# A change to a kernel

A Trainium2 kernel in Tile for eight cores. Each change is traced through the code before it is run; then its result is given, and at the end why.

## The inputs

From the reference program:

~~~python
kernel_name = 'mk_adaln_d2_jaxref_r8_6ee58f'
~~~

The reference program's inputs, by name, type and shape, before any split over the cores:

~~~text
L0_attn_x_bld: bfloat16 [32, 256, 128]
L0_attn_Wq: bfloat16 [128, 16, 64]
L0_attn_Wkv_down: bfloat16 [128, 32]
L0_attn_Wk_up: bfloat16 [32, 16, 64]
L0_attn_Wv_up: bfloat16 [32, 16, 64]
L0_attn_Wout: bfloat16 [16, 64, 128]
L0_ffn_sg_w: bfloat16 [256, 128]
L0_ffn_su_w: bfloat16 [256, 128]
L0_ffn_sd_w: bfloat16 [128, 256]
L0_ffn_router_w: bfloat16 [8, 128]
L0_ffn_routing_bias: bfloat16 [8]
L0_ffn_wg: bfloat16 [8, 256, 128]
L0_ffn_wu: bfloat16 [8, 256, 128]
L0_ffn_wd: bfloat16 [8, 128, 256]
L0_c: bfloat16 [32, 128]
L0_wmod: bfloat16 [128, 768]
L1_attn_W_z: bfloat16 [128, 128]
L1_attn_W_params: bfloat16 [96, 128]
L1_attn_conv_w: bfloat16 [128, 1, 4]
L1_attn_W_dt: bfloat16 [128, 64]
L1_attn_b_dt: bfloat16 [128]
L1_attn_A_log: bfloat16 [128, 16]
L1_attn_D: bfloat16 [128]
L1_attn_W_out: bfloat16 [128, 128]
L1_ffn_W_r: bfloat16 [128, 128]
L1_ffn_W_k: bfloat16 [128, 128]
L1_ffn_W_v: bfloat16 [128, 128]
L1_ffn_mu_r: bfloat16 [128]
L1_ffn_mu_k: bfloat16 [128]
L1_c: bfloat16 [32, 128]
L1_wmod: bfloat16 [128, 768]
~~~

## The kernel

This version passes the check below.

~~~python
import contextlib
import math
import concourse.bass as bass
import concourse.tile as tile
from concourse import mybir
F32, F16, BF16 = mybir.dt.float32, mybir.dt.float16, mybir.dt.bfloat16
AF = mybir.ActivationFunctionType
ALU = mybir.AluOpType
AX = mybir.AxisListType
NB = 4
T = 256
NT = NB * T
ALL = [list(range(8))]
LIMIT = 75.0
def input_shard_spec():
    b = ("core_a", "core_b", "hbm")
    return {
        "L0_attn_x_bld": (b, None, None),
        "L0_c": (b, None),
        "L1_c": (b, None),
    }
def kernel(tc, ins, outs):
    nc = tc.nc
    ins = {k: v[:] for k, v in ins.items()}
    out = outs[0][:]
    V, S, G, PE, SP = nc.vector, nc.scalar, nc.gpsimd, nc.tensor, nc.sync
    with tc.tile_pool(name="const", bufs=1) as cp, \
         tc.tile_pool(name="work", bufs=2) as wp, \
         tc.tile_pool(name="ps1", bufs=2, space=bass.MemoryType.PSUM) as p1, \
         tc.tile_pool(name="ps2", bufs=2, space=bass.MemoryType.PSUM) as p2, \
         tc.tile_pool(name="psa", bufs=2, space=bass.MemoryType.PSUM) as pa, \
         tc.tile_pool(name="dram", bufs=1, space=bass.MemoryType.DRAM) as dp:
        p1state = {"n": 0, "only": None}
        def ps1(dt=F32):
            p1state["n"] += 1
            tag = p1state["only"] or "AB" + str(p1state["n"] % 2)
            return p1.tile([128, 512 if dt == F32 else 1024], dt, name="ps1", tag=tag, bufs=1)
        def psden():
            return p1.tile([128, 512], F32, name="psden", tag="AB1", bufs=1)
        def ps2(dt=F32):
            return p2.tile([128, 2, 512 if dt == F32 else 1024], dt, name="ps2", tag="ps2")
        def psa(dt=F32):
            return pa.tile([128, 512], dt, name="psa", tag="psa")
        def ct(shape, dt, name):
            return cp.tile(shape, dt, name=name)
        cT = ct([128, 8], BF16, "cT")
        xb = ct([128, 8, 128], BF16, "xb")
        xsrc = ins["L0_attn_x_bld"].rearrange("b (p t) d -> p b (t d)", t=2)
        xv = xb[:].rearrange("p (b t) d -> p b (t d)", t=2)
        with nc.allow_non_contiguous_dma(reason="tiny"):
            S.dma_start(out=cT[:, 0:4], in_=ins["L0_c"].rearrange("b d -> d b"))
            S.dma_start(out=cT[:, 4:8], in_=ins["L1_c"].rearrange("b d -> d b"))
        S.dma_start(out=xv[:, 0:2], in_=xsrc[:, 0:2])
        tc.keep_in_program_order(S.preload_act_table_set("natural_log_exp_and_others"))
        wkvd = ct([128, 32], BF16, "wkvd")
        wmod = [ct([128, 768], BF16, "wmod0"), ct([128, 768], BF16, "wmod1")]
        G.dma_start(out=wmod[0][:], in_=ins["L0_wmod"])
        G.dma_start(out=wmod[1][:], in_=ins["L1_wmod"])
        wout = ct([128, 8, 128], BF16, "wout")
        G.dma_start(out=wout[:], in_=ins["L0_attn_Wout"].rearrange("(g two) k o -> (two k) g o", two=2))
        def tr(name, src, shape):
            t = ct(shape, BF16, name)
            SP.dma_start_transpose(out=t[:], in_=src)
            return t
        wkT = tr("wkT", ins["L0_attn_Wk_up"].rearrange("c h k -> c (h k)"), [128, 8, 32])
        wqT = tr("wqT", ins["L0_attn_Wq"].rearrange("d h k -> d (h k)"), [128, 8, 128])
        SP.dma_start(out=wkvd[:], in_=ins["L0_attn_Wkv_down"])
        SP.dma_start(out=xv[:, 2:4], in_=xsrc[:, 2:4])
        wvT = tr("wvT", ins["L0_attn_Wv_up"].rearrange("c h k -> c (h k)"), [128, 8, 32])
        rwT = ct([128, 8], BF16, "rwT")
        rbias = ct([128, 8], BF16, "rbias")
        cw = ct([128, 4], BF16, "cw")
        wdt = ct([128, 64], BF16, "wdt")
        vecs = ct([128, 4], BF16, "vecs")
        alog = ct([128, 16], BF16, "alog")
        sgT = tr("sgT", ins["L0_ffn_sg_w"], [128, 256])
        suT = tr("suT", ins["L0_ffn_su_w"], [128, 256])
        sdT = tr("sdT", ins["L0_ffn_sd_w"], [128, 2, 128])
        with nc.allow_non_contiguous_dma(reason="tiny"):
            SP.dma_start(out=rwT[:], in_=ins["L0_ffn_router_w"].rearrange("e d -> d e"))
            SP.dma_start(out=rbias[:], in_=ins["L0_ffn_routing_bias"].partition_broadcast(128))
        wgT = tr("wgT", ins["L0_ffn_wg"].rearrange("e i h -> (e i) h"), [128, 2048])
        wuT = tr("wuT", ins["L0_ffn_wu"].rearrange("e i h -> (e i) h"), [128, 2048])
        wdT = tr("wdT", ins["L0_ffn_wd"].rearrange("e h i -> (e h) i"), [128, 2, 1024])
        with nc.allow_non_contiguous_dma(reason="tiny"):
            SP.dma_start(out=cw[:], in_=ins["L1_attn_conv_w"].rearrange("e o k -> e (o k)"))
            SP.dma_start(out=wdt[:], in_=ins["L1_attn_W_dt"])
            SP.dma_start(out=alog[:], in_=ins["L1_attn_A_log"])
            for i, k in enumerate(("L1_attn_b_dt", "L1_attn_D", "L1_ffn_mu_r", "L1_ffn_mu_k")):
                SP.dma_start(out=vecs[:, i:i + 1], in_=ins[k].rearrange("(d o) -> d o", o=1))
        wzT = tr("wzT", ins["L1_attn_W_z"], [128, 128])
        wpT = tr("wpT", ins["L1_attn_W_params"], [128, 96])
        woT = tr("woT", ins["L1_attn_W_out"], [128, 128])
        wrT = tr("wrT", ins["L1_ffn_W_r"], [128, 128])
        wkkT = tr("wkkT", ins["L1_ffn_W_k"], [128, 128])
        wvvT = tr("wvvT", ins["L1_ffn_W_v"], [128, 128])
        idf = ct([128, 128], F32, "idf")
        V.memset(idf[:], 0.0)
        G.affine_select(out=idf[:], in_=idf[:], compare_op=ALU.not_equal, fill=1.0, base=0,
                        pattern=[[-1, 128]], channel_multiplier=1)
        idh = ct([128, 128], F16, "idh")
        V.memset(idh[:], 0.0)
        G.affine_select(out=idh[:], in_=idh[:], compare_op=ALU.not_equal, fill=1.0, base=0,
                        pattern=[[-1, 128]], channel_multiplier=1)
        oh = ct([128, 4, 32], BF16, "oh")
        V.memset(oh[:], 0.0)
        V.memset(oh[:, 0, 8:32], 1.0)
        for g in range(4):
            V.memset(oh[:, g, g:g + 5:4], 1.0)
        sel = ct([128, 4, 4, 32], BF16, "sel")
        G.memset(sel[:], 0.0)
        for o in (0, -4):
            G.affine_select(out=sel[:], in_=sel[:], compare_op=ALU.not_equal, fill=1.0, base=o,
                            pattern=[[-1, 4], [-32, 4], [0, 32]], channel_multiplier=1)
        nlo = ct([128, 1], F32, "nlo")
        nlo16 = ct([128, 4, 4], F32, "nlo16")
        G.memset(nlo16[:], 0.0)
        G.affine_select(out=nlo16[:], in_=nlo16[:], compare_op=ALU.not_equal, fill=1.0, base=0,
                        pattern=[[-1, 4], [-32, 4]], channel_multiplier=1)
        V.reduce_sum(out=nlo[:], in_=nlo16[:].rearrange("p a b -> p (a b)"), axis=AX.X)
        V.tensor_scalar_add(out=nlo[:], in0=nlo[:], scalar1=-1.0)
        ebase = ct([128, 8], F32, "ebase")
        V.memset(ebase[:], math.e)
        mhalf = ct([128, 4], F32, "mhalf")
        V.memset(mhalf[:], -0.5)
        cf = ct([128, 8], F32, "cf")
        V.tensor_copy(out=cf[:], in_=cT[:])
        th = ct([128, 8], F32, "th")
        S.activation(out=th[:], in_=cf[:], func=AF.Exp, scale=-1.0)
        sc = ct([128, 8], F32, "sc")
        V.tensor_scalar_add(out=th[:], in0=th[:], scalar1=1.0)
        V.reciprocal(out=th[:], in_=th[:])
        V.tensor_tensor(out=sc[:], in0=cf[:], in1=th[:], op=ALU.mult)
        sc3 = ct([128, 2, 3, 4], BF16, "sc3")
        scv = sc[:].rearrange("p (l b) -> p l b", l=2)
        for k in range(3):
            V.tensor_copy(out=sc3[:, :, k, :], in_=scv)
            if k < 2:
                V.tensor_tensor(out=scv, in0=scv, in1=sc3[:, :, k, :], op=ALU.subtract)
        mod = ct([128, 2, 6, 4], F32, "mod")
        pm = ps1()
        for l in range(2):
            for j in range(6):
                o = (l * 6 + j) * 12
                PE.matmul(pm[:, o:o + 12], lhsT=wmod[l][:, j * 128:(j + 1) * 128],
                          rhs=sc3[:, l].rearrange("p k b -> p (k b)"), start=True, stop=True)
        V.reduce_sum(out=mod[:].rearrange("p l j b -> p (l j) b"), in_=pm[:, 0:144].rearrange("p (lj k b) -> p lj b k", k=3, b=4), axis=AX.X)
        modv = mod[:].rearrange("p l (h j) b -> p j (l h) b", j=3)
        V.tensor_scalar_add(out=modv[:, 1], in0=modv[:, 1], scalar1=1.0)
        gate = ct([128, 4, 4, 128], F32, "gate")
        def gates():
            sg = ct([128, 4, 4], F32, "sg")
            V.tensor_scalar(out=sg[:], in0=modv[:, 2], scalar1=0.0, scalar2=2.0, op0=ALU.is_ge, op1=ALU.mult)
            V.tensor_scalar_add(out=sg[:], in0=sg[:], scalar1=-1.0)
            V.tensor_tensor(out=modv[:, 2], in0=modv[:, 2], in1=sg[:], op=ALU.mult)
            V.tensor_scalar_max(out=modv[:, 2], in0=modv[:, 2], scalar1=0.25)
            V.tensor_tensor(out=modv[:, 2], in0=modv[:, 2], in1=sg[:], op=ALU.mult)
            gm = ct([128, 4, 4], F32, "gm")
            gscr = dp.tile([4, 4, 128], F32, name="gscr")
            V.tensor_copy(out=gm[:], in_=modv[:, 2])
            V.tensor_scalar_mul(out=gm[:, 3], in0=gm[:, 3], scalar1=0.5)
            with nc.allow_non_contiguous_dma(reason="tiny"):
                SP.dma_start(out=gscr[:].rearrange("g b d -> d (g b)"), in_=gm[:].rearrange("p g b -> p (g b)"))
            for gi in range(4):
                SP.dma_start(out=gate[:, gi], in_=gscr[gi].partition_broadcast(128))
        wqk = ct([128, 4, 128], F16, "wqk")
        pq = ps2()
        for s_ in range(16):
            g, r = s_ // 4, s_ % 4
            o, j = 64 * (g // 2), (g % 2) * 4 + r
            PE.matmul(pq[:, g // 2, (s_ % 8) * 32:(s_ % 8) * 32 + 32], lhsT=wqT[o:o + 64, j, :], rhs=wkT[o:o + 64, j, :],
                      start=True, stop=True)
        S.mul(out=wqk[:].rearrange("p (a g) m -> p a (g m)", a=2), in_=pq[:, :, 0:256], mul=0.125)
        wkv4 = ct([128, 4, 32], BF16, "wkv4")
        G.tensor_copy(out=wkv4[:], in_=wkvd[:].unsqueeze(1).broadcast_to([128, 4, 32]))
        w2 = ct([128, 4, 128], F16, "w2")
        def make_w2():
            pw = ps2()
            for s_ in range(16):
                g, r = s_ // 4, s_ % 4
                o, j = 64 * (g // 2), (g % 2) * 4 + r
                PE.matmul(pw[32 * r:32 * r + 32, g // 2, (g % 2) * 128:(g % 2) * 128 + 128], lhsT=wvT[o:o + 64, j, :], rhs=wout[o:o + 64, j, :],
                          start=True, stop=True)
            S.copy(out=w2[:].rearrange("p (a g) m -> p a (g m)", a=2), in_=pw[:, :, 0:256])
        x = ct([128, 8, 128], F32, "x")
        epst = ct([128, 1], F32, "epst")
        V.memset(epst[:], 1e-5)
        def ln(gr, src, dt=F16, act=False, ps=ps1):
            mv = wp.tile([128, 4, 2], F32, name="mv", tag="mv")
            for t in range(4):
                st = wp.tile([128, 6], F32, name="st", tag="st", bufs=4)
                V.bn_stats(out=st[:], in_=src[:, 4 * gr + t, :])
                V.bn_aggr(out=mv[:, t, :], in_=st[:])
            rs = wp.tile([128, 4], F32, name="rs", tag="rs")
            if act:
                S.activation(out=rs[:], in_=mv[:, :, 1], func=AF.Ln, bias=epst[:, 0:1])
                S.activation(out=rs[:], in_=rs[:], func=AF.Exp, scale=-0.5)
            else:
                G.tensor_scalar(out=rs[:], in0=mv[:, :, 1], scalar1=1e-5, scalar2=None, op0=ALU.add)
                G.tensor_tensor(out=rs[:], in0=rs[:], in1=mhalf[:], op=ALU.pow)
            xn = wp.tile([128, 4, 128], dt, name="xn", tag="xn" + str(dt), bufs=1 if dt == F32 else 2)
            for t in range(4):
                V.tensor_scalar(out=xn[:, t, :], in0=src[:, 4 * gr + t, :], scalar1=mv[:, t, 0:1],
                                scalar2=rs[:, t:t + 1], op0=ALU.subtract, op1=ALU.mult)
            def trans():
                pt = ps(dt)
                for t in range(4):
                    PE.transpose(out=pt[:, t * 128:(t + 1) * 128], in_=xn[:, t, :],
                                 identity=(idf if dt == F32 else idh)[:])
                return pt[:, 0:512]
            return trans
        def nat(ap):
            return ap.rearrange("d (p t) -> d t p", t=2)
        def tp(ap):
            return ap.rearrange("d (t p) -> d t p", t=2)
        def resid(gr, gi, ps, src):
            tmp = wp.tile([128, 2, 2, 128], F32, name="tmp", tag="tmp", bufs=1)
            xs = x[:, 4 * gr:4 * gr + 4, :].rearrange("p (b t) d -> p b t d", t=2)
            V.tensor_tensor(out=tmp[:], in0=ps.rearrange("p (b t d) -> p b t d", b=2, t=2),
                            in1=gate[:, gi, 2 * gr:2 * gr + 2].unsqueeze(2).broadcast_to([128, 2, 2, 128]), op=ALU.mult)
            V.tensor_tensor(out=x[:, 4 * gr:4 * gr + 4, :], in0=src[:, 4 * gr:4 * gr + 4, :],
                            in1=tmp[:].rearrange("p b t d -> p (b t) d"), op=ALU.add)
        h1 = ct([128, NT], F16, "h1")
        qz = ct([128, 2, 8, 2, 256], BF16, "qz")
        qzv = qz[:].rearrange("p g r b d -> p (g r b d)").bitcast(F16).rearrange("p (k g c) -> p k g c", k=2, g=4)
        qT, zT = qzv[:, 0], qzv[:, 1]
        latT = ct([128, NT], F16, "latT")
        lat = ct([128, 8, 32], F16, "lat")
        def q_of(gr, g):
            c0 = gr * 512
            pq = ps2()[:, 0, :] if gr == 0 and g % 2 else ps1()[:]
            PE.matmul(pq, lhsT=wqk[:, g, :], rhs=h1[:, c0:c0 + 512], start=True, stop=True)
            if gr == 0 and g == 0:
                S.copy(out=qT[:, g, c0:c0 + 512], in_=pq)
            else:
                V.tensor_copy(out=qT[:, g, c0:c0 + 512], in_=pq)
        def qk(gr):
            tr_ = ln(gr, xb, act=True)
            yield
            pt = tr_()
            yield
            for b in (2 * gr, 2 * gr + 1):
                c0 = b * T
                if gr or b == 1:
                    V.tensor_scalar(out=nat(h1[:, c0:c0 + T]), in0=tp(pt[:, (b % 2) * T:(b % 2) * T + T]), scalar1=mod[:, 0, 1, b:b + 1],
                                    scalar2=mod[:, 0, 0, b:b + 1], op0=ALU.mult, op1=ALU.add)
                else:
                    S.activation(out=nat(h1[:, c0:c0 + T]), in_=tp(pt[:, (b % 2) * T:(b % 2) * T + T]), func=AF.Identity,
                                 scale=mod[:, 0, 1, b:b + 1], bias=mod[:, 0, 0, b:b + 1])
            yield
            c0 = gr * 512
            pl = ps1()
            PE.matmul(pl[:], lhsT=wkv4[:].rearrange("p a c -> p (a c)"), rhs=h1[:, c0:c0 + 512], start=True, stop=True)
            V.tensor_copy(out=latT[:, c0:c0 + 512], in_=pl[:])
            yield
            q_of(gr, 0)
            yield
            pl = ps1()
            for t in range(4):
                PE.matmul(pl[:, 32 * t:32 * t + 32], lhsT=h1[:, c0 + 128 * t:c0 + 128 * t + 128], rhs=wkvd[:],
                          start=True, stop=True)
            V.tensor_copy(out=lat[:, 4 * gr:4 * gr + 4, :].rearrange("p a c -> p (a c)"), in_=pl[:, 0:128])
            yield
            for g in range(1, 4):
                q_of(gr, g)
                yield
        marks = {}
        def attn_out(b):
            c0 = b * T
            po = ps1()
            for t in range(2):
                for g in range(4):
                    PE.matmul(po[:, t * 128:t * 128 + 128], lhsT=zT[:, g, c0 + t * 128:c0 + t * 128 + 128], rhs=w2[:, g, :],
                              start=(g == 0), stop=(g == 3))
                if t == 0:
                    yield
            tmp = wp.tile([128, 2, 128], F32, name="tmpa", tag="tmp", bufs=1)
            V.tensor_tensor(out=tmp[:], in0=po[:, 0:256].rearrange("p (t d) -> p t d", t=2),
                            in1=gate[:, 0, b:b + 1].broadcast_to([128, 2, 128]), op=ALU.mult)
            V.tensor_tensor(out=x[:, 2 * b:2 * b + 2, :], in0=xb[:, 2 * b:2 * b + 2, :], in1=tmp[:], op=ALU.add)
            yield
        live, zds, zus, dens = {}, {}, {}, {}
        def attn_s(h):
            i, hh = h // 2, h % 2
            b, g = i // 4, i % 4
            c0 = b * T
            ps = ps2()
            for k in range(2):
                for j in range(2):
                    r = 32 * (hh * 2 + j)
                    if k == 0:
                        PE.matmul(ps[:, j, 0:256], lhsT=latT[r:r + 32, c0:c0 + 128], rhs=qT[r:r + 32, g, c0:c0 + T], start=True, stop=True)
                    else:
                        PE.matmul(ps[:, j, 256:384], lhsT=latT[r:r + 32, c0 + 128:c0 + 256], rhs=qT[r:r + 32, g, c0 + 128:c0 + T], start=True, stop=True)
            return ps
        def attn_e(h, ps):
            pp = wp.tile([128, 2, 512], BF16, name="pp", tag="pp", bufs=6)
            marks["e"] = S.activation(out=pp[:, :, 0:384], in_=ps[:, :, 0:384], func=AF.Exp)
            dg = pp[:].rearrange("p j (k q) -> p j k q", q=256)[:, :, :, 0:128]
            marks["sel"] = G.affine_select(out=dg, in_=dg, compare_op=ALU.is_ge, fill=0.0, base=0,
                                           pattern=[[0, 2], [0, 2], [1, 128]], channel_multiplier=-1)
            live.setdefault(h // 2, []).append(pp)
        def attn_pv(i, k):
            b, g = i // 4, i % 4
            if k == 0:
                if g == 0:
                    dens[b] = psden()
                ps, o = dens[b], 0
            else:
                if g % 2 == 0:
                    zds[b] = psa()
                    PE.matmul(zds[b][:], lhsT=xb[:, 0, :], rhs=xb[:, 0:4, :], start=True, stop=True)
                ps, o = zds[b], (g % 2) * 256
            for t in range(2):
                for r in range(4):
                    lh = lat[:, 2 * b + t, :] if k else oh[:, g, :]
                    src = live[i][r // 2][:, r % 2, 0:256] if t == 0 else live[i][r // 2][:, r % 2, 256:384]
                    if k:
                        PE.matmul(ps[32 * r:32 * r + 32, o + t * 128:o + 256], lhsT=lh, rhs=src, start=(t == 0), stop=(t == 1))
                    else:
                        PE.matmul(ps[32 * r:32 * r + 32, t * 128:256], lhsT=lh, rhs=src, start=(g == 0 and t == 0), stop=(g == 3 and t == 1),
                                  skip_group_check=True)
            if k and g % 2:
                zu = wp.tile([128, 2, 256], F32, name="zu", tag="zu", bufs=3)
                marks["zu"] = V.tensor_copy(out=zu[:].rearrange("p a q -> p (a q)"), in_=ps[:])
                zus[b, g // 2] = zu
            if k:
                live.pop(i)
        def norm(b):
            c0 = b * T
            rd = wp.tile([128, 256], F32, name="rd", tag="rd", bufs=1)
            S.activation(out=rd[:], in_=dens[b][:, 0:256], func=AF.Ln)
            marks["rd"] = S.activation(out=rd[:], in_=rd[:], func=AF.Exp, scale=-1.0)
            rh = wp.tile([128, 2, 256], BF16, name="rh", tag="rh", bufs=1)
            V.tensor_copy(out=rh[:, 0], in_=rd[:])
            V.scalar_tensor_tensor(out=rh[:, 1], in0=rh[:, 0], scalar=nlo[:, 0:1], in1=rd[:], op0=ALU.mult, op1=ALU.add)
            yield
            yield
            yield
            for a in range(2):
                pr = ps1()
                for g in range(2):
                    PE.matmul(pr[:, g * 256:g * 256 + 256], lhsT=sel[:, 2 * a + g].rearrange("p r d -> p (r d)"), rhs=rh[:, 1], start=True, stop=True)
                v = lambda ap: ap.rearrange("p g (q t) -> p g t q", t=2)
                marks["z"] = V.tensor_tensor(out=zT[:, 2 * a:2 * a + 2, c0:c0 + T].rearrange("p g (t q) -> p g t q", t=2),
                                             in0=v(zus[b, a][:]), in1=v(pr[:].rearrange("p (g q) -> p g q", g=2)), op=ALU.mult)
                yield
        blk = ct([128, 4], F32, "blk")
        V.memset(blk[:], 1.0)
        G.affine_select(out=blk[:], in_=blk[:], compare_op=ALU.is_ge, fill=0.0, base=0, pattern=[[-32, 4]], channel_multiplier=1)
        G.affine_select(out=blk[:], in_=blk[:], compare_op=ALU.is_ge, fill=0.0, base=31, pattern=[[32, 4]], channel_multiplier=-1)
        aq = ct([128, 2, 4, 2], F32, "aq")
        l2m = ct([128, 8], F32, "l2m")
        flag = ct([1, 1], mybir.dt.int32, "flag")
        def bound(gr):
            c0 = gr * 512
            V.tensor_reduce(out=aq[:, gr], in_=qT[:, :, c0:c0 + 512].rearrange("p g (b t) -> p g b t", b=2), op=ALU.max, axis=AX.X,
                            apply_absolute_value=True)
            sq = wp.tile([128, 4, 32], F32, name="sq", tag="sq", bufs=1)
            lt = lat[:, 4 * gr:4 * gr + 4, :]
            V.tensor_tensor(out=sq[:], in0=lt, in1=lt, op=ALU.mult)
            V.reduce_sum(out=l2m[:, 4 * gr:4 * gr + 4], in_=sq[:], axis=AX.X)
        def bound_flag():
            aqf = aq[:].rearrange("p a g b -> p (a g b)")
            V.tensor_tensor(out=aqf, in0=aqf, in1=aqf, op=ALU.mult)
            lm = ct([128, 1], F32, "lm")
            V.reduce_max(out=lm[:], in_=l2m[:], axis=AX.X)
            pb = ps1()
            PE.matmul(pb[0:4, 0:16], lhsT=blk[:], rhs=aqf, start=True, stop=True)
            qm = ct([4, 1], F32, "qm")
            V.reduce_max(out=qm[:], in_=pb[0:4, 0:16], axis=AX.X)
            pb = ps1()
            PE.matmul(pb[0:1, 0:128], lhsT=lm[:], rhs=idf[:], start=True, stop=True)
            PE.matmul(pb[0:1, 128:132], lhsT=qm[:], rhs=idf[0:4, 0:4], start=True, stop=True)
            b2 = ct([1, 2], F32, "b2")
            V.reduce_max(out=b2[:, 0:1], in_=pb[0:1, 0:128], axis=AX.X)
            V.reduce_max(out=b2[:, 1:2], in_=pb[0:1, 128:132], axis=AX.X)
            V.tensor_tensor(out=b2[:, 0:1], in0=b2[:, 0:1], in1=b2[:, 1:2], op=ALU.mult)
            V.tensor_scalar(out=flag[:], in0=b2[:, 0:1], scalar1=LIMIT * LIMIT, scalar2=None, op0=ALU.is_le)
        def slow_attn(b, g):
            c0 = b * T
            z = psa()
            for t in range(2):
                n = 128 * (t + 1)
                sb = wp.tile([128, 4, 256], F32, name="sb", tag="sb", bufs=1)
                for a in range(2):
                    ps = ps2()
                    for j in range(2):
                        r = 32 * (2 * a + j)
                        PE.matmul(ps[:, j, 0:n], lhsT=qT[r:r + 32, g, c0 + 128 * t:c0 + 128 * t + 128], rhs=latT[r:r + 32, c0:c0 + n], start=True, stop=True)
                    V.tensor_copy(out=sb[:, 2 * a:2 * a + 2, 0:n], in_=ps[:, :, 0:n])
                dg = sb[:, :, 128 * t:128 * t + 128]
                G.affine_select(out=dg, in_=dg, compare_op=ALU.is_ge, fill=-3e38, base=0, pattern=[[0, 4], [-1, 128]], channel_multiplier=1)
                mx = wp.tile([128, 4], F32, name="mx", tag="mx", bufs=1)
                V.reduce_max(out=mx[:], in_=sb[:, :, 0:n], axis=AX.X)
                V.tensor_tensor(out=sb[:, :, 0:n], in0=sb[:, :, 0:n], in1=mx[:].unsqueeze(2).broadcast_to([128, 4, n]), op=ALU.subtract)
                S.activation(out=sb[:, :, 0:n], in_=sb[:, :, 0:n], func=AF.Exp)
                V.reduce_sum(out=mx[:], in_=sb[:, :, 0:n], axis=AX.X)
                V.reciprocal(out=mx[:], in_=mx[:])
                p16 = wp.tile([128, 4, 256], F16, name="p16", tag="sl")
                V.tensor_tensor(out=p16[:, :, 0:n], in0=sb[:, :, 0:n], in1=mx[:].unsqueeze(2).broadcast_to([128, 4, n]), op=ALU.mult)
                for k in range(t + 1):
                    pt = ps1(F16)
                    for r in range(4):
                        PE.transpose(out=pt[:, r * 128:r * 128 + 128], in_=p16[:, r, k * 128:k * 128 + 128], identity=idh[:])
                    pT = wp.tile([128, 512], F16, name="pT", tag="xe", bufs=3)
                    V.tensor_copy(out=pT[:], in_=pt[:, 0:512])
                    for r in range(4):
                        PE.matmul(z[32 * r:32 * r + 32, 128 * t:128 * t + 128], lhsT=lat[:, 2 * b + k, :], rhs=pT[:, r * 128:r * 128 + 128],
                                  start=(k == 0), stop=(k == t))
            V.tensor_copy(out=tp(zT[:, g, c0:c0 + T]), in_=nat(z[:, 0:256]))
        h2 = ct([128, NT], F16, "h2")
        wscr = dp.tile([2, 8, 512], F16, name="wscr")
        cscr = dp.tile([2, 16, 512], F16, name="cscr")
        cB = ct([128, 2, 16, 512], F16, "cB")
        rw32 = ct([128, 8], F32, "rw32")
        rb32 = ct([128, 8], F32, "rb32")
        NE = 9
        def router(gr):
            c0 = gr * 512
            tr_ = ln(gr, x, F32, act=(gr == 0))
            yield
            yield
            pt = tr_()
            yield
            h32 = wp.tile([128, 512], F32, name="h32", tag="h32", bufs=1)
            for b in (2 * gr, 2 * gr + 1):
                o = (b % 2) * T
                V.tensor_scalar(out=h32[:, o:o + T], in0=pt[:, o:o + T], scalar1=mod[:, 0, 4, b:b + 1], scalar2=mod[:, 0, 3, b:b + 1],
                                op0=ALU.mult, op1=ALU.add)
            V.tensor_copy(out=h2[:, c0:c0 + 512], in_=h32[:])
            yield
            pl = ps1()
            for t in range(4):
                PE.matmul(pl[:, t * 8:t * 8 + 8], lhsT=h32[:, t * 128:(t + 1) * 128], rhs=rw32[:], start=True, stop=True)
            yield
            lg = wp.tile([128, 4, 8], F32, name="lg", tag="lg")
            V.tensor_tensor(out=lg[:], in0=pl[:, 0:32].rearrange("p (t e) -> p t e", t=4),
                            in1=rb32[:].unsqueeze(1).broadcast_to([128, 4, 8]), op=ALU.add)
            m12 = wp.tile([128, 2, 4], F32, name="m12", tag="m12")
            V.reduce_max(out=m12[:, 0], in_=lg[:], axis=AX.X)
            ge1 = wp.tile([128, 4, 8], F32, name="ge1", tag="ge1")
            l2 = wp.tile([128, 4, 8], F32, name="l2", tag="l2")
            fl = lambda a: a[:].rearrange("p a b -> p (a b)")
            bc = lambda v: v.unsqueeze(2).broadcast_to([128, 4, 8])
            V.tensor_tensor(out=ge1[:], in0=lg[:], in1=bc(m12[:, 0]), op=ALU.is_ge)
            V.scalar_tensor_tensor(out=fl(l2), in0=fl(ge1), scalar=-1e30, in1=fl(lg), op0=ALU.mult, op1=ALU.add)
            V.reduce_max(out=m12[:, 1], in_=l2[:], axis=AX.X)
            V.tensor_tensor(out=l2[:], in0=l2[:], in1=bc(m12[:, 1]), op=ALU.is_ge)
            m12f = m12[:].rearrange("p a b -> p (a b)")
            V.tensor_scalar_mul(out=m12f, in0=m12f, scalar1=-1.0)
            if gr == 0:
                S.activation(out=m12f, in_=m12f, func=AF.Exp)
            else:
                G.tensor_tensor(out=m12f, in0=ebase[:], in1=m12f, op=ALU.pow)
            V.tensor_scalar_add(out=m12f, in0=m12f, scalar1=1.0)
            V.reciprocal(out=m12f, in_=m12f)
            sm = wp.tile([128, 4], F32, name="sm", tag="sm")
            V.tensor_tensor(out=sm[:], in0=m12[:, 0], in1=m12[:, 1], op=ALU.add)
            V.reciprocal(out=sm[:], in_=sm[:])
            V.tensor_tensor(out=m12[:], in0=m12[:], in1=sm[:].unsqueeze(1).broadcast_to([128, 2, 4]), op=ALU.mult)
            V.tensor_tensor(out=ge1[:], in0=ge1[:], in1=bc(m12[:, 0]), op=ALU.mult)
            V.tensor_tensor(out=l2[:], in0=l2[:], in1=bc(m12[:, 1]), op=ALU.mult)
            wt = wp.tile([128, 8, 4], F16, name="wt", tag="wt")
            V.tensor_tensor(out=wt[:].rearrange("p e t -> p t e"), in0=ge1[:], in1=l2[:], op=ALU.add)
            yield
            yield
            yield
            yield
            pw_ = ps1(F16)
            PE.transpose(out=pw_[0:32, 0:128], in_=wt[:].rearrange("p e t -> p (e t)"), identity=idh[:])
            wr = wp.tile([32, 128], F16, name="wr", tag="wr")
            V.tensor_copy(out=wr[:], in_=pw_[0:32, 0:128])
            SP.dma_start(out=wscr[gr].rearrange("e (t p) -> (e t) p", t=4), in_=wr[:])
            for q in range(4):
                SP.dma_start(out=cB[:, gr, 2 * q:2 * q + 2, :], in_=wscr[gr, 2 * q:2 * q + 2, :].partition_broadcast(128))
            yield
        def experts(gr):
            acc = psa()
            c0 = gr * 512
            hx = h2[:, c0:c0 + 512]
            W, sls, hes = {}, {}, {}
            def gate_up(e):
                if e == 0:
                    W[e] = sgT[:], suT[:], sdT[:], hx
                else:
                    o = (e - 1) * 256
                    xet = wp.tile([128, 512], F16, name="xe", tag="xe", bufs=3)
                    G.tensor_tensor(out=xet[:], in0=cB[:, gr, e - 1, :], in1=hx, op=ALU.mult)
                    W[e] = wgT[:, o:o + 256], wuT[:, o:o + 256], wdT[:, :, (e - 1) * 128:e * 128], xet[:]
                pg = ps2()
                sls[e] = wp.tile([128, 2, 512], F16, name="sl", tag="sl")
                for j in range(2):
                    PE.matmul(pg[:, j, :], lhsT=W[e][0][:, j * 128:(j + 1) * 128], rhs=hx, start=True, stop=True)
                marks["silu"] = S.activation(out=sls[e][:], in_=pg[:], func=AF.Silu)
            def up(e):
                hes[e] = wp.tile([128, 2, 512], F16, name="he", tag="he", bufs=3)
                for j in range(2):
                    pu = ps1()
                    marks["pe"] = PE.matmul(pu[:], lhsT=W[e][1][:, j * 128:(j + 1) * 128], rhs=W[e][3], start=True, stop=True)
                    marks["dve"] = V.tensor_tensor(out=hes[e][:, j, :], in0=pu[:], in1=sls[e][:, j, :], op=ALU.mult)
            def down(e):
                for t in range(4):
                    for j in range(2):
                        PE.matmul(acc[:, t * 128:(t + 1) * 128], lhsT=hes[e][:, j, t * 128:(t + 1) * 128], rhs=W[e][2][:, j, :],
                                  start=(e == 0 and t == 0 and j == 0), stop=(e == NE - 1 and j == 1), skip_group_check=True)
            gate_up(0)
            for e in range(NE):
                if e + 1 < NE:
                    gate_up(e + 1)
                up(e)
                if e:
                    down(e - 1)
                yield
            down(NE - 1)
            resid(gr, 1, acc[:], x)
        h3 = ct([128, NB, T + 3], F16, "h3")
        dcw = ct([128, 4, 128], F16, "dcw")
        wdtT = ct([64, 128], BF16, "wdtT")
        vf = ct([128, 4], F32, "vf")
        A = ct([128, 16], F32, "A")
        dgA = ct([128, 16, 128], BF16, "dgA")
        dgM = ct([128, 16, 128], BF16, "dgM")
        wrA = ct([128, 2, 128], F16, "wrA")
        wkA = ct([128, 2, 128], F16, "wkA")
        h4 = ct([128, NB, T + 1], F16, "h4")
        def ssm_consts():
            V.memset(h3[:, :, 0:3], 0.0)
            V.memset(h4[:, :, 0:1], 0.0)
            idb = ct([128, 128], BF16, "idb")
            V.tensor_copy(out=idb[:], in_=idh[:])
            yield
            pt = ps1(BF16)
            PE.transpose(out=pt[0:64, 0:128], in_=wdt[:], identity=idb[:])
            V.tensor_copy(out=wdtT[:], in_=pt[0:64, 0:128])
            yield
            V.tensor_copy(out=vf[:], in_=vecs[:])
            S.activation(out=A[:], in_=alog[:], func=AF.Exp)
            V.tensor_scalar_mul(out=A[:], in0=A[:], scalar1=-1.0)
            mk = ct([128, 16], F32, "mk")
            V.tensor_scalar(out=mk[:], in0=A[:], scalar1=-1e-5, scalar2=None, op0=ALU.is_gt)
            rA = ct([128, 16], F32, "rA")
            V.tensor_scalar_add(out=rA[:], in0=A[:], scalar1=1e-10)
            V.scalar_tensor_tensor(out=rA[:], in0=mk[:], scalar=-1.0, in1=rA[:], op0=ALU.mult, op1=ALU.add)
            V.reciprocal(out=rA[:], in_=rA[:])
            nm = ct([128, 16], F32, "nm")
            V.tensor_scalar(out=nm[:], in0=mk[:], scalar1=-1.0, scalar2=1.0, op0=ALU.mult, op1=ALU.add)
            V.tensor_tensor(out=rA[:], in0=rA[:], in1=nm[:], op=ALU.mult)
            omu = ct([128, 2], F32, "omu")
            V.tensor_scalar(out=omu[:], in0=vf[:, 2:4], scalar1=-1.0, scalar2=1.0, op0=ALU.mult, op1=ALU.add)
            bi = lambda n: idb[:].unsqueeze(1).broadcast_to([128, n, 128])
            bs = lambda v, n: v.unsqueeze(2).broadcast_to([128, n, 128])
            G.tensor_tensor(out=dcw[:], in0=bi(4), in1=bs(cw[:], 4), op=ALU.mult)
            yield
            for q in range(4):
                o = slice(4 * q, 4 * q + 4)
                G.tensor_tensor(out=dgA[:, o], in0=bi(4), in1=bs(rA[:, o], 4), op=ALU.mult)
                G.tensor_tensor(out=dgM[:, o], in0=bi(4), in1=bs(mk[:, o], 4), op=ALU.mult)
                yield
            for i, (wa, w) in enumerate(((wrA, wrT), (wkA, wkkT))):
                G.tensor_scalar(out=wa[:, 0, :], in0=w[:], scalar1=vf[:, 2 + i:3 + i], scalar2=0.0, op0=ALU.mult, op1=ALU.add)
                G.tensor_scalar(out=wa[:, 1, :], in0=w[:], scalar1=omu[:, i:i + 1], scalar2=0.0, op0=ALU.mult, op1=ALU.add)
        sz = ct([128, NT], F16, "sz")
        u = ct([128, NT], F16, "u")
        uS = ct([128, NB, T], F16, "uS")
        dtS = ct([128, NB, T], F32, "dtS")
        dtu = ct([128, NB, T], BF16, "dtu")
        ut = ct([64, NT], F16, "ut")
        cTs = ct([16, NT], F16, "cTs")
        def fl2(ap):
            return ap.rearrange("p b t -> p (b t)")
        def ssm_pre(gr, ps):
            c0 = gr * 512
            B = slice(2 * gr, 2 * gr + 2)
            tr_ = ln(gr, x, ps=ps)
            yield
            pt = tr_()
            for b in (2 * gr, 2 * gr + 1):
                o = (b % 2) * T
                S.activation(out=nat(h3[:, b, 3:]), in_=tp(pt[:, o:o + T]), func=AF.Identity, scale=mod[:, 1, 1, b:b + 1], bias=mod[:, 1, 0, b:b + 1])
            yield
            pc = ps()
            for k in range(4):
                PE.matmul(pc[:], lhsT=dcw[:, k, :], rhs=h3[:, B, k:k + T], start=(k == 0), stop=(k == 3))
            S.activation(out=u[:, c0:c0 + 512], in_=pc[:], func=AF.Silu)
            pp_ = ps()
            PE.matmul(pp_[0:64, :], lhsT=wpT[:, 0:64], rhs=h3[:, B, 3:], start=True, stop=True)
            V.tensor_copy(out=ut[:, c0:c0 + 512], in_=pp_[0:64, :])
            yield
            pz = ps()
            PE.matmul(pz[:], lhsT=wzT[:], rhs=h3[:, B, 3:], start=True, stop=True)
            S.activation(out=sz[:, c0:c0 + 512], in_=pz[:], func=AF.Silu)
            pd = ps()
            PE.matmul(pd[:], lhsT=wdtT[:], rhs=ut[:, c0:c0 + 512], start=True, stop=True)
            pdr = pd[:].rearrange("p (b t) -> p b t", b=2)
            S.activation(out=dtS[:, B, 1:], in_=pdr[:, :, 0:T - 1], func=AF.Softplus, bias=vf[:, 0:1])
            S.activation(out=dtS[:, B, 0:1], in_=pdr[:, :, 0:1], func=AF.Softplus, bias=vf[:, 0:1])
            u2 = u[:, c0:c0 + 512].rearrange("p (b t) -> p b t", b=2)
            V.tensor_copy(out=uS[:, B, 1:], in_=u2[:, :, 0:T - 1])
            V.tensor_copy(out=uS[:, B, 0:1], in_=u2[:, :, 0:1])
            G.tensor_tensor(out=dtu[:, B], in0=dtS[:, B], in1=uS[:, B], op=ALU.mult)
            yield
            pcT = ps()
            PE.matmul(pcT[0:16, :], lhsT=wpT[:, 80:96], rhs=h3[:, B, 3:], start=True, stop=True)
            V.tensor_copy(out=cTs[:, c0:c0 + 512], in_=pcT[0:16, :])
            SP.dma_start(out=cscr[gr], in_=cTs[:, c0:c0 + 512])
            for q in range(4):
                SP.dma_start(out=cB[:, gr, q * 4:q * 4 + 4, :], in_=cscr[gr, q * 4:q * 4 + 4, :].partition_broadcast(128))
            yield
        yg = ct([128, NT], F16, "yg")
        def ssm(gr):
            c0 = gr * 512
            B = slice(2 * gr, 2 * gr + 2)
            y = psa()
            live2 = {}
            pfs = {}
            def front(n):
                a = wp.tile([128, 2, T], F32, name="a", tag="a", bufs=4)
                S.activation(out=a[:], in_=dtS[:, B], func=AF.Exp, scale=A[:, n:n + 1])
                ee = wp.tile([128, 2, T], F16, name="ee", tag="ee", bufs=3)
                marks["act"] = S.activation(out=ee[:], in_=a[:], func=AF.Copy, bias=-1.0)
                fa = wp.tile([128, 2, T], F16, name="fa", tag="fa", bufs=3)
                marks["pool"] = G.tensor_tensor(out=fa[:], in0=ee[:], in1=uS[:, B], op=ALU.mult)
                if n % 2 == 0:
                    pfs[n // 2] = ps2()
                pf = pfs[n // 2][:, n % 2, :]
                PE.matmul(pf, lhsT=dgA[:, n, :], rhs=fl2(fa[:]), start=True, stop=False)
                marks["pe"] = PE.matmul(pf, lhsT=dgM[:, n, :], rhs=fl2(dtu[:, B]), start=False, stop=True)
                live2[n] = a, pf
            def back(n):
                a, pf = live2.pop(n)
                hs = wp.tile([128, 2, T], F16, name="hs", tag="hs", bufs=3)
                for b in range(2):
                    V.tensor_tensor_scan(out=hs[:, b, :], data0=a[:, b, :], data1=pf[:, b * T:b * T + T],
                                         initial=0.0, op0=ALU.mult, op1=ALU.add)
                hc = wp.tile([128, 2, T], F16, name="hc", tag="hc", bufs=3)
                marks["dve"] = V.tensor_tensor(out=fl2(hc[:]), in0=fl2(hs[:]), in1=cB[:, gr, n, :], op=ALU.mult)
                PE.matmul(y[:], lhsT=idh[:], rhs=fl2(hc[:]), start=(n == 0), stop=(n == 15))
            front(0)
            front(1)
            for n in range(16):
                if n + 2 < 16:
                    front(n + 2)
                back(n)
                yield
            ysb = wp.tile([128, 512], F32, name="ysb", tag="ysb", bufs=1)
            V.scalar_tensor_tensor(out=ysb[:], in0=u[:, c0:c0 + 512], scalar=vf[:, 1:2], in1=y[:], op0=ALU.mult, op1=ALU.add)
            for b in range(2):
                V.tensor_tensor(out=tp(yg[:, c0 + b * T:c0 + b * T + T]), in0=nat(ysb[:, b * T:b * T + T]),
                                in1=nat(sz[:, c0 + b * T:c0 + b * T + T]), op=ALU.mult)
        mine = ct([128, 2, 2, 256], BF16, "mine")
        every = qz
        def tail(gr):
            c0 = gr * 512
            B = slice(2 * gr, 2 * gr + 2)
            po = ps1()
            for t in range(4):
                PE.matmul(po[:, t * 128:(t + 1) * 128], lhsT=yg[:, c0 + t * 128:c0 + t * 128 + 128], rhs=woT[:], start=True, stop=True)
            resid(gr, 2, po[:], x)
            yield
            tr_ = ln(gr, x)
            yield
            pt = tr_()
            for b in (2 * gr, 2 * gr + 1):
                o = (b % 2) * T
                S.activation(out=nat(h4[:, b, 1:]), in_=tp(pt[:, o:o + T]), func=AF.Identity, scale=mod[:, 1, 4, b:b + 1], bias=mod[:, 1, 3, b:b + 1])
            yield
            pk, pr_ = ps1(), ps1()
            for i in range(2):
                PE.matmul(pk[:], lhsT=wkA[:, i, :], rhs=h4[:, B, 1 - i:T + 1 - i], start=(i == 0), stop=(i == 1))
            for b in range(2):
                for t in range(2):
                    for i in range(2):
                        PE.matmul(pr_[:, b * T + t * 128:b * T + t * 128 + 128], lhsT=h4[:, 2 * gr + b, 1 - i + t:T + 1 - i:2], rhs=wrA[:, i, :],
                                  start=(i == 0), stop=(i == 1))
            ka = wp.tile([128, 512], F16, name="ka", tag="ka", bufs=1)
            S.activation(out=ka[:], in_=pk[:], func=AF.Relu)
            k2 = wp.tile([128, 512], F16, name="k2", tag="k2", bufs=1)
            for b in range(2):
                o = b * T
                V.tensor_tensor(out=tp(k2[:, o:o + T]), in0=nat(ka[:, o:o + T]), in1=nat(ka[:, o:o + T]), op=ALU.mult)
            tr_ = wp.tile([128, 512], F32, name="tr_", tag="tr_", bufs=1)
            S.activation(out=tr_[:], in_=pr_[:], func=AF.Tanh, scale=0.5)
            rg = wp.tile([128, 2, 2, 128], F32, name="rg", tag="rg", bufs=1)
            v4 = lambda ap: ap.rearrange("p (b t d) -> p b t d", b=2, t=2)
            for b in range(2):
                V.scalar_tensor_tensor(out=rg[:, b], in0=v4(tr_[:])[:, b], scalar=1.0,
                                       in1=gate[:, 3, 2 * gr + b].unsqueeze(1).broadcast_to([128, 2, 128]), op0=ALU.add, op1=ALU.mult)
            yield
            pv = ps1()
            for t in range(4):
                PE.matmul(pv[:, t * 128:(t + 1) * 128], lhsT=k2[:, t * 128:(t + 1) * 128], rhs=wvvT[:], start=True, stop=True)
            V.tensor_tensor(out=rg[:], in0=rg[:], in1=v4(pv[:]), op=ALU.mult)
            V.tensor_tensor(out=mine[:, gr].rearrange("p b (t d) -> p (b t) d", t=2), in0=rg[:].rearrange("p b t d -> p (b t) d"),
                            in1=x[:, 4 * gr:4 * gr + 4, :], op=ALU.add)
            send(gr)
            yield
        def send(gr):
            with tc.collective(replica_groups=ALL, shared_outs=[every[:, gr]], sems=1) as cc:
                (recv,) = cc.sems
                inc = cc.remote_dma_broadcast_einops(every[:, gr], mine[:, gr], remote_sem=recv, repeat="R p b d -> S p R b d")
                cc.wait_inc(recv, inc, acquire=[every[:, gr]])
            for b in range(2):
                SP.dma_start(out=out.rearrange("(r b) (p t) d -> b p r (t d)", b=NB, t=2)[2 * gr + b], in_=every[:, gr, :, b, :])
        def weave(main, filler=None, at=()):
            for i, _ in enumerate(main):
                if filler is not None and i in at:
                    next(filler, None)
            if filler is not None:
                for _ in filler:
                    pass
        def drain(g):
            for _ in g:
                pass
        ET = mybir.EngineType
        drain(qk(0))
        p1state["only"] = "AB0"
        gates()
        make_w2()
        warm = psa()
        for _ in range(18):
            PE.matmul(warm[:], lhsT=xb[:, 0, :], rhs=xb[:, 0:4, :], start=True, stop=True)
        fill = {h: [] for h in range(40)}
        def place(gen, hs):
            for h in hs:
                fill[h].append(gen)
        def bflag():
            with tc.issue_after(marks["zu"].ins):
                bound(0)
                V.tensor_copy(out=rw32[:], in_=rwT[:])
                V.tensor_copy(out=rb32[:], in_=rbias[:])
            yield
            with tc.issue_after(marks["zu"].ins):
                bound(1)
            yield
            with tc.issue_after(marks["zu"].ins):
                bound_flag()
            yield
        norms = [norm(b) for b in range(NB)]
        outs_ = [attn_out(b) for b in range(NB)]
        rt0 = router(0)
        place(qk(1), range(1, 12))
        for b in range(3):
            place(norms[b], range(8 * b + 10, 8 * b + 15))
            place(outs_[b], range(8 * b + 15, 8 * b + 18))
        place(bflag(), [14, 17, 20])
        place(rt0, range(26, 34))
        with tc.manual_schedule(engines={ET.PE}):
            pss = {0: attn_s(0), 1: attn_s(1)}
            for h in range(34):
                if h < 32:
                    attn_e(h, pss.pop(h))
                if h >= 2:
                    attn_pv(h // 2 - 1, h % 2)
                for gen in fill[h]:
                    next(gen, None)
                if h + 2 < 32:
                    pss[h + 2] = attn_s(h + 2)
            next(norms[3])
            drain(rt0)
            drain(norms[3])
        fr = nc.values_load(flag[0:1, 0:1], min_val=0, max_val=1)
        with tc.If(fr == 0):
            for b in range(NB):
                for g in range(4):
                    slow_attn(b, g)
            for b in range(3):
                drain(attn_out(b))
            drain(router(0))
        p1state["only"] = None
        drain(outs_[3])
        with tc.issue_after(marks["sel"].ins):
            for gr in range(2):
                G.memset(every[:, gr, 0, 0, 0:1], 0.0)
        def after(gen, ms):
            while True:
                with contextlib.ExitStack() as es:
                    for m in ms:
                        es.enter_context(tc.issue_after(m.ins))
                    if next(gen, 0) == 0:
                        return
                yield
        sc_ = after(ssm_consts(), [marks[k] for k in ("sel", "e", "z")])
        rt1 = router(1)
        ex0 = experts(0)
        for i in range(12):
            next(rt1, None)
            if i % 2:
                next(ex0, None)
        drain(rt1)
        weave(ex0, sc_, at=(0, 1, 2, 3, 4, 5, 6, 7, 8))
        weave(experts(1), ssm_pre(0, psa), at=(1, 2, 3, 4, 5))
        weave(ssm(0), ssm_pre(1, ps1), at=(1, 2, 3, 4, 5))
        weave(ssm(1), tail(0), at=(2, 4, 6, 8, 10))
        for _ in tail(1):
            pass
~~~

## The check

Each version is built for the chip and then run in the instruction-level simulator with its race detector on. The run must end, and the outputs must be finite and agree with the reference within bounds. A version can fail by a data race, a semaphore race, a deadlock, NaN or inf, wrong values, a read of memory that it has not written, or a refusal by the build. The simulator fills memory that was never written with NaN and refuses most reads of bytes that still belong to an earlier tile. Tile gives a tile its slot at its first write; tiles of one tag take their slots in the order in which the code first writes them, while other ready work may be reordered; a deadlock over slots is found when the kernel is built. The race detector takes semaphore waits and drains, with what follows from them, as order. Queue order serves between TensorE's matmuls and transposes, except in the row-tile case below; on another engine it does not order a compute instruction's write after an earlier compute instruction's read, whatever the distance. It also counts as data races, when nothing orders them, two engines on one PSUM bank and 32-partition quadrant, reads included; two matmuls from different row tiles of one tiling mode into one bank and quadrant; and two Pool instructions in which different Q7 cores both read or both write the same 16 partitions, the cores being counted from each operand's start partition. A wait on an engine's compute instruction covers its earlier compute instructions. Most reads of SBUF or PSUM bytes last written under another tensor's name are refused, padding included.

## Change 1, to the kernel above

~~~diff
--- before.py
+++ after.py
@@ -272,8 +272,6 @@
                 for g in range(4):
                     PE.matmul(po[:, t * 128:t * 128 + 128], lhsT=zT[:, g, c0 + t * 128:c0 + t * 128 + 128], rhs=w2[:, g, :],
                               start=(g == 0), stop=(g == 3))
-                if t == 0:
-                    yield
             tmp = wp.tile([128, 2, 128], F32, name="tmpa", tag="tmp", bufs=1)
             V.tensor_tensor(out=tmp[:], in0=po[:, 0:256].rearrange("p (t d) -> p t d", t=2),
                             in1=gate[:, 0, b:b + 1].broadcast_to([128, 2, 128]), op=ALU.mult)
@@ -309,7 +307,8 @@
             else:
                 if g % 2 == 0:
                     zds[b] = psa()
-                    PE.matmul(zds[b][:], lhsT=xb[:, 0, :], rhs=xb[:, 0:4, :], start=True, stop=True)
+                    for _ in range(3 if i < 4 else 1):
+                        PE.matmul(zds[b][:], lhsT=xb[:, 0, :], rhs=xb[:, 0:4, :], start=True, stop=True)
                 ps, o = zds[b], (g % 2) * 256
             for t in range(2):
                 for r in range(4):
@@ -354,21 +353,26 @@
         flag = ct([1, 1], mybir.dt.int32, "flag")
         def bound(gr):
             c0 = gr * 512
-            V.tensor_reduce(out=aq[:, gr], in_=qT[:, :, c0:c0 + 512].rearrange("p g (b t) -> p g b t", b=2), op=ALU.max, axis=AX.X,
-                            apply_absolute_value=True)
+            for g in range(4):
+                V.tensor_reduce(out=aq[:, gr, g], in_=qT[:, g, c0:c0 + 512].rearrange("p (b t) -> p b t", b=2), op=ALU.max, axis=AX.X,
+                                apply_absolute_value=True)
+                yield
             sq = wp.tile([128, 4, 32], F32, name="sq", tag="sq", bufs=1)
             lt = lat[:, 4 * gr:4 * gr + 4, :]
             V.tensor_tensor(out=sq[:], in0=lt, in1=lt, op=ALU.mult)
             V.reduce_sum(out=l2m[:, 4 * gr:4 * gr + 4], in_=sq[:], axis=AX.X)
+            yield
         def bound_flag():
             aqf = aq[:].rearrange("p a g b -> p (a g b)")
             V.tensor_tensor(out=aqf, in0=aqf, in1=aqf, op=ALU.mult)
             lm = ct([128, 1], F32, "lm")
             V.reduce_max(out=lm[:], in_=l2m[:], axis=AX.X)
+            yield
             pb = ps1()
             PE.matmul(pb[0:4, 0:16], lhsT=blk[:], rhs=aqf, start=True, stop=True)
             qm = ct([4, 1], F32, "qm")
             V.reduce_max(out=qm[:], in_=pb[0:4, 0:16], axis=AX.X)
+            yield
             pb = ps1()
             PE.matmul(pb[0:1, 0:128], lhsT=lm[:], rhs=idf[:], start=True, stop=True)
             PE.matmul(pb[0:1, 128:132], lhsT=qm[:], rhs=idf[0:4, 0:4], start=True, stop=True)
@@ -486,7 +490,7 @@
                 else:
                     o = (e - 1) * 256
                     xet = wp.tile([128, 512], F16, name="xe", tag="xe", bufs=3)
-                    G.tensor_tensor(out=xet[:], in0=cB[:, gr, e - 1, :], in1=hx, op=ALU.mult)
+                    marks["xe"] = G.tensor_tensor(out=xet[:], in0=cB[:, gr, e - 1, :], in1=hx, op=ALU.mult)
                     W[e] = wgT[:, o:o + 256], wuT[:, o:o + 256], wdT[:, :, (e - 1) * 128:e * 128], xet[:]
                 pg = ps2()
                 sls[e] = wp.tile([128, 2, 512], F16, name="sl", tag="sl")
@@ -718,24 +722,29 @@
         gates()
         make_w2()
         warm = psa()
-        for _ in range(18):
+        for _ in range(22):
             PE.matmul(warm[:], lhsT=xb[:, 0, :], rhs=xb[:, 0:4, :], start=True, stop=True)
+        for _ in range(4):
+            PE.matmul(warm[:], lhsT=h1[:, 0:128], rhs=h1[:, 0:512], start=True, stop=True)
         fill = {h: [] for h in range(40)}
         def place(gen, hs):
             for h in hs:
                 fill[h].append(gen)
         def bflag():
-            with tc.issue_after(marks["zu"].ins):
-                bound(0)
-                V.tensor_copy(out=rw32[:], in_=rwT[:])
-                V.tensor_copy(out=rb32[:], in_=rbias[:])
-            yield
-            with tc.issue_after(marks["zu"].ins):
-                bound(1)
-            yield
-            with tc.issue_after(marks["zu"].ins):
-                bound_flag()
-            yield
+            V.tensor_copy(out=rw32[:], in_=rwT[:])
+            V.tensor_copy(out=rb32[:], in_=rbias[:])
+            yield from bound(0)
+            yield from bound(1)
+            yield from bound_flag()
+            yield
+        def after(gen, ms):
+            while True:
+                with contextlib.ExitStack() as es:
+                    for m in ms:
+                        es.enter_context(tc.issue_after(marks[m].ins))
+                    if next(gen, 0) == 0:
+                        return
+                yield
         norms = [norm(b) for b in range(NB)]
         outs_ = [attn_out(b) for b in range(NB)]
         rt0 = router(0)
@@ -743,7 +752,7 @@
         for b in range(3):
             place(norms[b], range(8 * b + 10, 8 * b + 15))
             place(outs_[b], range(8 * b + 15, 8 * b + 18))
-        place(bflag(), [14, 17, 20])
+        place(after(bflag(), ["zu"]), range(12, 27))
         place(rt0, range(26, 34))
         with tc.manual_schedule(engines={ET.PE}):
             pss = {0: attn_s(0), 1: attn_s(1)}
@@ -772,20 +781,12 @@
         with tc.issue_after(marks["sel"].ins):
             for gr in range(2):
                 G.memset(every[:, gr, 0, 0, 0:1], 0.0)
-        def after(gen, ms):
-            while True:
-                with contextlib.ExitStack() as es:
-                    for m in ms:
-                        es.enter_context(tc.issue_after(m.ins))
-                    if next(gen, 0) == 0:
-                        return
-                yield
-        sc_ = after(ssm_consts(), [marks[k] for k in ("sel", "e", "z")])
+        sc_ = after(ssm_consts(), ["xe", "silu", "dve"])
         rt1 = router(1)
         ex0 = experts(0)
         for i in range(12):
             next(rt1, None)
-            if i % 2:
+            if i % 3 == 2:
                 next(ex0, None)
         drain(rt1)
         weave(ex0, sc_, at=(0, 1, 2, 3, 4, 5, 6, 7, 8))
~~~

### Trace

1. Hunks, in the diff's order.
 - `attn_out`: the mid-tile yield goes (tile `po`, tag AB0).
 - `attn_pv`: the dummy matmul into `zds[b]` (tag psa) runs three times for i<4.
 - `bound`: one reduce becomes four, with yields (`aq`, `sq`, `l2m`); `bound_flag` gains yields.
 - `experts`: `marks["xe"]` is recorded.
 - Warm-up: 22 matmuls on `xb`, plus 4 on `h1`.
 - `bflag` loses its own `issue_after`, and `after` moves up and takes mark names.
 - Placement becomes `range(12, 27)`.
 - `sc_` follows "xe", "silu", "dve", and `ex0` advances when `i % 3 == 2`.

2. `attn_out`. Does the full run meet `zT` unwritten? `norms[b]` sits at 8b+10..8b+14: its first three trips make `rd`/`rh` and idle, the fourth and fifth write `zT` for a=0 and a=1. `outs_[b]` starts at 8b+15, so for b=0 the writes trace at 13 and 14 and the reads at 15. The first trip now does both t halves, the second returns, and the third `next(gen, None)` is harmless. `po` is no longer held over a yield, so AB0 is under less pressure.

3. `attn_pv`. `PE.matmul(zds[b][:], ..., start=True, stop=True)` repeated writes the same 512 fp32 columns, one bank. All are full-array matmuls (K=128, one row tile) on one engine. The real groups then begin with `start=(t == 0)` on each 32-partition slice. For r=0, t=0 it covers o..o+256; t=1 adds on o+128..o+256. That `start` clears the bits for the bank in that quadrant, and for odd g (o=256) the earlier 0..256 result is already finished and its data stays, as the Trainium skill's PSUM page says only bits are cleared. The repeats change no value.

4. Warm-up. `h1[:, 0:128]` and `h1[:, 0:512]` are F16, both operands alike, output [128, 512] fp32. Who wrote them? `drain(qk(0))` wrote both b=0 and b=1, columns 0..511, under the name `h1` before this line. Columns 512 and up are not read. `warm` is read by nobody; its psa slot is released after its last matmul and the third psa tile takes it.

5. `bound`. `aq[:, gr, g]` is [128, 2]; the input `qT[:, g, c0:c0+512]` as p b t is [128, 2, 256], reduced over t to [128, 2]. Four trips fill all of `aq[:, gr]`, the same 8 values as before. It is a VectorE free-axis reduce from SBUF to SBUF, legal.

6. Trips of `after(bflag(), ["zu"])`. Does it finish before `nc.values_load(flag...)`? Yields: 5 in `bound(0)`, 5 in `bound(1)`, 2 in `bound_flag`, 1 final, so 13, and the fourteenth `next` ends it. Slots 12..26 number 15.
 - h=12: `rw32`, `rb32`, g=0 of gr 0.
 - h=16: `sq` for gr 0.
 - h=17..20: the reduces of gr 1; h=21: its `sq`.
 - h=22: squares and `lm`; h=23: first `pb`; h=24: second `pb` and `flag`.
 
 The wrapper tests `next(gen, 0) == 0`; a yielded None is not 0, so it does not stop early.

7. Is `qT` for gr 1 complete at h=17? `qk(1)` is placed at 1..11 and has nine yields; the last `q_of(1, 3)` falls at h=9. `lat` for gr 1 falls at h=6. Both precede. `rw32` is written at h=12 and first read by rt0's logits matmul at h=30. `rb32` is likewise read at h=31.

8. Does `marks["zu"]` exist at h=12? It is set when k=1 and g is odd: i=1 has k=1 at h=5. At h=23 the newest is from h=21 (i=9). The edge binds only VectorE instructions of the block and points at an earlier-traced copy; that copy needs `attn_pv` matmuls traced before it and a `zu` slot. The sixth `zu` (h=25) needs the third, from h=13, whose reader `norms[1]` a=0 runs at h=21. No cycle.

9. AB0 around h=23 under `manual_schedule`. `fill[23]` holds `outs_[1]`, then `bflag`. `po` is written, read by VectorE; then `pb` is written and read by `reduce_max` in the same trip. At h=24 the second `pb` follows `qm`. The PE queue waits for VectorE reductions whose inputs (`aq`, `l2m`) depend on nothing PE issues later. rt0 first takes AB0 at h=28.

10. rt0 and the remaining fillers. At h=31 `outs_[2]` writes `po` before rt0's `lg` read of `pl` is traced. `lg` needs only `pl` and `rb32`, so VectorE, which is not in the manual list, can run it first and free the slot. `po` now has both halves there, but its first write is at the same place and still depends on the same release.

11. `i % 3 == 2`. Router trips: the third (i=2) writes `pt`, the fourth (i=3) reads it into `h32`. The first `ex0` trip now falls at i=2, between them. `up(0)` asks for two AB tiles; j=1 has the tag of `pt` and waits for `h32`. Could that lock? `h32` needs `pt`, `mod` and its own slot, whose last reader is rt0's logits matmul, all earlier. The `he` product for j=1 waits on `pu`, but VectorE and PE are free to take `h32` ahead of it, as no manual schedule or `issue_after` holds either here. The wait resolves. At i=5 `lg` has read `pl` (written at i=4) before `ex0` steps.

12. `ex0` yields nine times, four in the loop (i=2, 5, 8, 11), five in `weave`. `sc_` therefore gets five trips and the remaining three are drained in the same `weave`, so `dcw`, `dgA`, `wrA` are traced before `ssm_pre(0)`.

13. Mark names for `sc_`. "xe" is set by `gate_up(1)` on the first `ex0` trip at i=2; "silu" and "dve" on that trip too. `after` looks them up at each step, no KeyError. Each edge binds GpSimd, ScalarE or VectorE instructions to ones traced earlier. `ssm_consts` takes one AB tile, `pt`, written by the transpose after `idb`; `idb` waits for an earlier `he` product, which of the AB tiles needs only earlier `pu` tiles. No backward edge arises.

14. `qz` is aliased by `every`. The bound reads now stretch to h=20, yet remain ahead of `G.memset(every...)` in the code, and Tile's tracking orders the memset after those of them that share its bytes. No new SBUF tile appears, so space stands.

15. Weighing. The riskiest new access is `up(0)` at i=2 asking for AB while `pt` is unread; the `h32` line, independent of that `pu`, closes it. Next is `bound(1)` reading `qT`, closed by `qk(1)` ending at h=9. No fault was found, so a pass is the forecast.

Verdict before the run: it passes the check (chance of passing: 86 in 100).

### Result

The version passed the check.

## Why change 1 passed

A near version deadlocked:

~~~text
concourse.bass_interp.DeadlockException: Deadlock detected!
Tile ps1_926 (needed by I-927, InstMatmult from kernel.py::374) is waiting for a slot of tag 'AB0' of pool 'ps1' (bufs=1); all of that tag's slots are held by ps1_921.
If the tiles on a line above must be live at the same time, raise bufs= for their tag or give some of them another tag.
Core 0, ins I-929, InstTensorReduce from kernel.py::376 deadlocked waiting for instruction I-927, InstMatmult from kernel.py::374 to complete in instruction I-929
Core 0, ins I-931, InstMatmult from kernel.py::292 deadlocked waiting for instruction I-927, InstMatmult from kernel.py::374 to start in instruction I-931
[cut]
~~~

From that version to this one:

~~~diff
--- before.py
+++ after.py
@@ -273,6 +273,4 @@
                     PE.matmul(po[:, t * 128:t * 128 + 128], lhsT=zT[:, g, c0 + t * 128:c0 + t * 128 + 128], rhs=w2[:, g, :],
                               start=(g == 0), stop=(g == 3))
-                if t == 0:
-                    yield
             tmp = wp.tile([128, 2, 128], F32, name="tmpa", tag="tmp", bufs=1)
             V.tensor_tensor(out=tmp[:], in0=po[:, 0:256].rearrange("p (t d) -> p t d", t=2),
~~~

The weak place is tag AB0 with `bufs=1` while `p1state["only"] = "AB0"` puts both `attn_out` and `bound_flag` on it, with PE in written order under `manual_schedule`. `place(after(bflag(), ["zu"]), range(12, 27))` brings the two `pb` tiles of `bound_flag` to h=23 and h=24, while `place(outs_[b], range(8 * b + 15, 8 * b + 18))` runs `outs_[1]` at h=23, 24 and 25, earlier in each trip's fill list.

With `if t == 0: yield`, `po` would be half written at h=23, then `pb` asked for AB0 in the same trip, and the t=1 matmuls of `po` would come only at h=24. PE keeps that order, so `pb` waits for the slot of `po`, and `po` cannot finish until PE passes the `pb` matmul.

The near run shows this: the matmul at kernel.py::374 waits for AB0 held by ps1_921, the `InstTensorReduce` at 376 waits for it, and the matmul at 292, a score matmul of `attn_s` written after it on PE, waits for it to start. The message does not name ps1_921, but at h=23 `po` is the only AB0 tile with PE writes still to come, and the numbers 922 to 925 before ps1_926 fit its four t=0 matmuls.

The line that keeps it right is the removal: all eight `po` matmuls and the one VectorE read of it are now traced in one trip, before `pb`. The rule comes from the code and the message: one slot, PE in written order.

On a chip. No chip run of this version is shown, and a pass in the simulator leaves that open.

The trace in hindsight. The forecast was right. Steps 2 and 9 decided it: `po` is "no longer held over a yield", and at h=23 it is written and read before `pb`. 

Step 8 holds on recount: `zu` copies fall at odd i with k=1, so h=5, 9, 13, 17, 21, 25, 29, 33; with `bufs=3` the sixth takes over the slot of the third, and `norms[1]`, at 18..22, reads that one on its fourth trip, h=21. Step 11 is inexact in one detail: the If arm's `drain(router(0))` takes an `h32` tile after rt0 does, so in the code the last reader of that slot before rt1 is the arm's logits matmul. It is still earlier, so the step's conclusion stands.

Step 11's order of `h32` against the `he` product rested on free scheduling of VectorE; the pass settles it for the simulator.

To carry over. When a generator that holds a `bufs=1` PSUM tile is interleaved with another generator on the same tag under a manual PE order, check for each yield between the tile's first write and its last PE write that no other generator asks for that tag there.
